# Order of the VectorE work at the end of the expert loop: the last output pairs and the additions of the late chunks

A Trainium2 kernel in raw Bass, reviewed for correctness before it was run.

## The reference

~~~python
import numpy as np
import jax
import jax.numpy as jnp
def _softmax(x, axis=-1):
    return jax.nn.softmax(x, axis=axis)
def _gelu(x):
    return jax.nn.gelu(x, approximate=True)
def _silu(x):
    return jax.nn.silu(x)
def _sigmoid(x):
    return jax.nn.sigmoid(x)
def _layernorm(x, axis=-1, eps=1e-05):
    m = jnp.mean(x, axis=axis, keepdims=True)
    v = jnp.var(x, axis=axis, keepdims=True)
    return (x - m) / jnp.sqrt(v + eps)
def _scatter_add(tgt, idx, src, axis=0):
    return tgt.at[idx].add(src)
def _segment_sum(src, seg, n):
    return jax.ops.segment_sum(src, seg, n)
kernel_name = 'mk_seq_preln_d1_jaxref_r8_c82277'
def setup_inputs(seed: int=0):
    np.random.seed(seed)
    _w = jnp.asarray
    def _L0_attn_setup():
        import jax, jax.numpy as jnp
        import numpy as np
        D_ATT_IN = 128
        NUM_HEADS = 16
        D_Q = 64
        D_V = 64
        D_MODEL = 128
        def _trunc_normal(key, shape, std):
            return jax.random.truncated_normal(key, -3.0, 3.0, shape, dtype=jnp.float32) * std
        key = jax.random.key(seed)
        k_x, k_q, k_k, k_v, k_o = jax.random.split(key, 5)
        def init_w(k, out_f, in_f):
            s = np.sqrt(2.0 / (in_f + out_f))
            return _trunc_normal(k, (out_f, in_f), s)
        return {'in_features': jax.random.normal(k_x, (4, 256, D_ATT_IN), dtype=jnp.float32), 'w_q': init_w(k_q, NUM_HEADS * D_Q, D_ATT_IN), 'w_k': init_w(k_k, NUM_HEADS * D_Q, D_ATT_IN), 'w_v': init_w(k_v, NUM_HEADS * D_V, D_ATT_IN), 'w_o': init_w(k_o, D_MODEL, NUM_HEADS * D_V)}
    _L0_attn_in = _L0_attn_setup()
    def _L0_ffn_setup():
        import jax, jax.numpy as jnp
        import numpy as np
        E, K, D, H = (8, 2, 128, 256)
        B, S = (1, 128)
        def _grouped_swiglu(x_sorted, counts, w1, w2, w3):
            if hasattr(jax.lax, 'ragged_dot'):
                gs = counts.astype(jnp.int32)
                h = jax.nn.silu(jax.lax.ragged_dot(x_sorted, w1, gs)) * jax.lax.ragged_dot(x_sorted, w3, gs)
                return jax.lax.ragged_dot(h, w2, gs)
            pos = jnp.arange(x_sorted.shape[0])
            eid = jnp.searchsorted(jnp.cumsum(counts), pos, side='right')
            out = jnp.zeros((x_sorted.shape[0], w2.shape[-1]), x_sorted.dtype)
            for e in range(w1.shape[0]):
                xm = jnp.where((eid == e)[:, None], x_sorted, 0.0)
                he = jax.nn.silu(xm @ w1[e]) * (xm @ w3[e])
                out = out + he @ w2[e]
            return out
        key = jax.random.key(seed)
        k0, k1, k2, k3, k4 = jax.random.split(key, 5)
        sD = 1.0 / np.sqrt(D)
        sH = 1.0 / np.sqrt(H)
        return {'hidden_states': jax.random.normal(k0, (B, S, D), jnp.float32), 'gate_w': jax.random.normal(k1, (E, D), jnp.float32) * sD, 'w1': jax.random.normal(k2, (E, D, H), jnp.float32) * sD, 'w2': jax.random.normal(k3, (E, H, D), jnp.float32) * sH, 'w3': jax.random.normal(k4, (E, D, H), jnp.float32) * sD}
    _L0_ffn_in = _L0_ffn_setup()
    _d = {'L0_attn_in_features': _L0_attn_in['in_features'], 'L0_attn_w_q': _L0_attn_in['w_q'], 'L0_attn_w_k': _L0_attn_in['w_k'], 'L0_attn_w_v': _L0_attn_in['w_v'], 'L0_attn_w_o': _L0_attn_in['w_o'], 'L0_ffn_gate_w': _L0_ffn_in['gate_w'], 'L0_ffn_w1': _L0_ffn_in['w1'], 'L0_ffn_w2': _L0_ffn_in['w2'], 'L0_ffn_w3': _L0_ffn_in['w3']}
    _x0 = _d['L0_attn_in_features']
    _d['L0_attn_in_features'] = jax.random.normal(jax.random.fold_in(jax.random.key(seed), 1), (4, 1024, 128), dtype=_x0.dtype)
    del _x0
    return _d
def reference(L0_attn_in_features, L0_attn_w_q, L0_attn_w_k, L0_attn_w_v, L0_attn_w_o, L0_ffn_gate_w, L0_ffn_w1, L0_ffn_w2, L0_ffn_w3):
    def _L0_attn_ref(in_features, w_q, w_k, w_v, w_o):
        import jax, jax.numpy as jnp
        import numpy as np
        D_ATT_IN = 128
        NUM_HEADS = 16
        D_Q = 64
        D_V = 64
        D_MODEL = 128
        def _trunc_normal(key, shape, std):
            return jax.random.truncated_normal(key, -3.0, 3.0, shape, dtype=jnp.float32) * std
        q = jnp.einsum('oi,bsi->bso', w_q, in_features)
        k = jnp.einsum('oi,bsi->bso', w_k, in_features)
        v = jnp.einsum('oi,bsi->bso', w_v, in_features)
        s = in_features.shape[-2]
        scores = jnp.einsum('bqd,bkd->bqk', q, k) / jnp.sqrt(jnp.asarray(k.shape[-1], q.dtype))
        causal = jnp.tril(jnp.ones((s, s), dtype=bool))
        scores = jnp.where(causal[None, :, :], scores, -jnp.inf)
        att = jax.nn.softmax(scores, axis=-1)
        ctx = jnp.einsum('bqk,bkd->bqd', att, v)
        return jnp.einsum('oi,bsi->bso', w_o, ctx)
    def _L0_ffn_ref(hidden_states, gate_w, w1, w2, w3):
        import jax, jax.numpy as jnp
        import numpy as np
        E, K, D, H = (8, 2, 128, 256)
        B, S = (1, 128)
        def _grouped_swiglu(x_sorted, counts, w1, w2, w3):
            if hasattr(jax.lax, 'ragged_dot'):
                gs = counts.astype(jnp.int32)
                h = jax.nn.silu(jax.lax.ragged_dot(x_sorted, w1, gs)) * jax.lax.ragged_dot(x_sorted, w3, gs)
                return jax.lax.ragged_dot(h, w2, gs)
            pos = jnp.arange(x_sorted.shape[0])
            eid = jnp.searchsorted(jnp.cumsum(counts), pos, side='right')
            out = jnp.zeros((x_sorted.shape[0], w2.shape[-1]), x_sorted.dtype)
            for e in range(w1.shape[0]):
                xm = jnp.where((eid == e)[:, None], x_sorted, 0.0)
                he = jax.nn.silu(xm @ w1[e]) * (xm @ w3[e])
                out = out + he @ w2[e]
            return out
        x = hidden_states.reshape(-1, D)
        N = x.shape[0]
        scores = jax.nn.softmax(x @ gate_w.T, axis=-1)
        top_scores, sel = jax.lax.top_k(scores, K)
        sel_flat = sel.T.reshape(-1)
        scores_flat = top_scores.T.reshape(-1)
        order = jnp.argsort(sel_flat, stable=True)
        tok_sorted = order % N
        scores_sorted = scores_flat[order]
        counts = jnp.bincount(sel_flat, length=E)
        x_sorted = x[tok_sorted]
        y = _grouped_swiglu(x_sorted, counts, w1, w2, w3)
        weighted = y * scores_sorted[:, None]
        out = jnp.zeros((N, D), x.dtype).at[tok_sorted].add(weighted)
        return out.reshape(hidden_states.shape)
    x = L0_attn_in_features
    x = x + _L0_attn_ref(_layernorm(x, axis=-1), L0_attn_w_q, L0_attn_w_k, L0_attn_w_v, L0_attn_w_o)
    x = x + _L0_ffn_ref(_layernorm(x, axis=-1), L0_ffn_gate_w, L0_ffn_w1, L0_ffn_w2, L0_ffn_w3)
    return x
_drawn_inputs = setup_inputs
def setup_inputs(seed=0):
    import zlib
    import numpy as np
    out = dict(_drawn_inputs(seed))
    spreads = {}
    factors = {}
    for name, (base, spread) in spreads.items():
        noise = np.random.default_rng([zlib.crc32(name.encode()), seed]).standard_normal(out[name].shape)
        drawn = base * np.exp(spread * noise) if base else spread * noise
        out[name] = jnp.asarray(drawn.astype(out[name].dtype))
    for name, factor in factors.items():
        out[name] = (out[name] * factor).astype(out[name].dtype)
    return out
~~~

## The kernel before

This version passed the check below.

Parts that the change does not touch are left out, as marked.

~~~python
from contextlib import ExitStack
import numpy as np
import concourse.bass as bass
from concourse import mybir
P = 128
B, S, D = 4, 1024, 128
E, H, K = 8, 256, 2
F_ATT = 1024
EPS = 1e-5
N_TOK = B * S
QT = S // P
N_TILES = B * QT
HALF_QT = QT // 2
ORDER = list(range(HALF_QT))
for _b in range(B):
    for _i in range(HALF_QT):
        late = [_b * QT + HALF_QT + _i]
        early = [(_b + 1) * QT + _i] if _b + 1 < B else []
        ORDER += late + early
assert sorted(ORDER) == list(range(N_TILES))
FC = F_ATT // P
GROUPS = [(a, 4) for a in range(0, N_TILES, 4)]
MOST = max(n for _, n in GROUPS)
NG = len(GROUPS)
ROWS_RING = 16
DMAS = (4, 5)
GROUPS_OF = {a + n: gr for gr, (a, n) in enumerate(GROUPS) for n in range(GROUPS[gr][1])}
ROW = D + 4
VG = D + E
COL_DEST, COL_W = D, D + 1
STRETCH = N_TOK + P
LANES = 8
OUT_LANES = 2 * LANES
MOST_TILES = (K * N_TOK + E * (P - 1)) // P
NT = MOST_TILES
LISTED = -(-NT // LANES) * LANES
SPARE = LISTED - K * N_TOK // P
HALF = 4
ROWS_HALF = K * P * sum(n for _, n in GROUPS[:HALF + 1])
NT0 = (ROWS_HALF - E * (P - 1)) // P // LANES * LANES
NEAR = 16
FAR, LATER = 6, 63
SOWN = 3
LEVELS = (HALF, FAR, len(GROUPS) - 1, len(GROUPS) - 1)
SEG = len(LEVELS) * E
# ... lines 46 to 49 left out
N_PARTS = 5
REST_AT = [8, 9, 10, 12, 14, 16, 18]
M0 = NT0 // LANES
XS_ROWS = E * STRETCH + SPARE * P
YB_ROWS = K * N_TOK + (E + SPARE) * P
MASK = -3.0e38
IN_RANGE = "counts add up to K * N_TOK, and the expert number of a list entry is clamped to E - 1"
WIDE = H // P * D
SET = 2 * H
LIST0 = 4
RING, AHEAD = 4, 3
LEAD, LAG = 4, 3
FIN = 4
SOW_LAG = 5
STORED = (K * P * (N_TILES - SOWN) + E * (P - 1)) // P
BY_PE = NT - STORED
NF = N_TILES // FIN
ZF = 3
CHUNKS = [(0, 2), (4, 4), (6, 4), (12, 4), (14, 4), (20, 4), (22, 4), (28, 2)]
N_EARLY, N_LATER = 5, 7
FETCH_AT = [66, 67, 68, 69, 70]
ADD_AT = [59, 61, 62, 64, 65]
REST_OF = (STORED // OUT_LANES, STORED % OUT_LANES)
# ... lines 73 to 76 left out
XT_LEAD, TV_LEAD, S_LEAD = 3, 2, 1
STAT1_GROUP, STAT1_EARLY = 4, 12
WARM, WARM_ON = 5, 8
NORM1_LEAD, NORM1_BY_DVE = 4, 8
PV_LAG, X1_LAG, NORM2_LAG = 1, 2, 3
ROUTE_LAG, RANK_LAG, WEIGH_LAG = 2, 3, 4
def build(nc, x, w_q, w_k, w_v, w_o, gate_w, w1, w2, w3, out):
    f32, bf16 = mybir.dt.float32, mybir.dt.bfloat16
    i32, u32 = mybir.dt.int32, mybir.dt.uint32
    ALU, ACT, AX = mybir.AluOpType, mybir.ActivationFunctionType, mybir.AxisListType
    ds = bass.ds
    xs = nc.dram_tensor("expert_rows", (XS_ROWS, ROW), f32, kind="Internal").ap()
    yb = nc.dram_tensor("choice_rows", (YB_ROWS, D), f32, kind="Internal").ap()
    ctx = ExitStack()
    with ctx:
        def sb(name, shape, dt=f32):
            return ctx.enter_context(nc.sbuf_tensor(name, shape, dt))
        def pb(name):
            return ctx.enter_context(nc.psum_tensor(name, [P, 512], f32))
        def sem(name):
            return ctx.enter_context(nc.semaphore(name))
        three = sb("three", [P, K + 1, N_TILES, VG])
        X = three[:, 0, :, :]
        done = sb("done", [P, N_EARLY, FIN, D])
        W = sb("W", [P, E * SET])
        We = W[:, :].rearrange("p (e c) -> p e c", e=E)
# ... lines 103 to 117 left out
        XX = sb("XX", [P, N_TILES, P])
        TL = three[:, 1:, :, :].rearrange("p k t c -> p (k t c)")[:, 0:N_TILES * (P + VG)].rearrange(
# ... lines 120 to 125 left out
        PT = sb("PT", [P, 2, S])
        woT = PT[:, 0, 0:FC * P].rearrange("p (c q) -> p c q", c=FC)
        MT = PT[:, 1, 0:P]
# ... lines 129 to 142 left out
        NL = len(LEVELS)
# ... lines 144 to 163 left out
        pS = [ctx.enter_context(nc.psum_tensor(f"scores{i}", [P, 1024], f32)) for i in range(2)]
# ... lines 165 to 196 left out
        sum2, last0, last1 = sem("sum2"), sem("last0"), sem("last1")
        assert NF - N_EARLY == LAG
        yf_in = [sem(f"yf_in{c}") for c in range(NF)]
        sum0, sum1, out_done = sem("sum0"), sem("sum1"), sem("out_done")
        N_DESTS = 2 + (NF - 2) // 2
        N_CONST, N_PADS, M_TILES = 6, 12 + K * N_DESTS, LISTED // LANES
# ... lines 203 to 230 left out
        RANKS = pM[:, 0:(MOST + 2) * E]
        LAST_SLOT = N_TILES - 1 + LANES
        LAST_WIDE = N_TILES - HALF_QT
        assert RANK_LAG <= LANES
        assert BY_PE <= len(pick) and STORED // OUT_LANES == (NT - 1) // OUT_LANES
        LAST = NF - 1
        yv = yb[0:K * N_TOK, :].rearrange("(k c p i) d -> p k c i d", k=K, c=NF, i=FIN)
# ... lines 238 to 241 left out
        PAIR = [0, 1, 7, 0, 1, 7, 6, 0]
        LAST_TURN = NT - LEAD
        ACC = [bank[7], bank[6]]
# ... lines 245 to 250 left out
        def pair_before(t):
            return next((n for n in range(t - 1, -1, -1) if pair_bank(n) == pair_bank(t)), None)
        assert pair_bank(LAST_TURN - 1) == 6 and pair_bank(LAST_TURN - 2) == 7 and STORED >= LAST_TURN - LAG
        assert all(pair_before(t) == t - RING for t in range(LANES, LAST_TURN + 1))
        def stores_in(eng, t0, t1):
# ... lines 256 to 258 left out
        def fetch_last(eng, k):
            eng.dma_start(yf[:, LAST - N_EARLY, k, :, :], yv[:, k, LAST, :, :]).then_inc(yf_in[LAST], 16)
        def write_last(eng, h):
            n, z = pieces(LAST)[h]
            eng.wait_ge(last1, h + 1)
            eng.dma_start(ov[:, n:n + z, :], X[:, n:n + z, 0:D]).then_inc(out_done, 16)
        block = ctx.enter_context(nc.Block())
        @block.sync
        def _(sp):
# ... lines 268 to 290 left out
            for k in range(K):
                sp.dma_start(yv[:, k, LAST, :, :], padrows[:, 0:FIN, 0:D]).then_inc(y_zero, 16)
            def load(m, pads=(), between=False):
                _, firsts = nc.values_load_multi_w_load_instructions(
                    row0[0:1, ds(m * LANES, LANES)], engines=[sp.engine], min_val=0, max_val=XS_ROWS - P,
                    skip_runtime_bounds_check_because=IN_RANGE)
                for j, r in enumerate(firsts):
                    if isinstance(m, int) and m * LANES + j >= NT:
                        break
                    if not isinstance(m, int) or m >= 1:
# ... lines 301 to 322 left out
            def fetch(c):
                for k in range(K):
                    if c < N_EARLY:
                        for n, z in pieces(c):
                            i = 0 if n == CHUNKS[c][0] else 2
                            sp.dma_start(three[:, 1 + k, n:n + z, 0:D], yv[:, k, c, i:i + z, :]).then_inc(yf_in[c], 16)
                    else:
                        sp.dma_start(yf[:, c - N_EARLY, k, :, :], yv[:, k, c, :, :]).then_inc(yf_in[c], 16)
            def write(c):
                sp.wait_ge(sum0, c + 1)
# ... lines 333 to 344 left out
            for m in range(FETCH_AT[0] // LANES, M_TILES):
                load(m, between=True)
            for c in range(N_EARLY):
                write(c)
            stores_in(sp, 0, LATER)
            for c in range(N_EARLY, LAST):
                fetch(c)
            stores_in(sp, LATER, STORED)
# ... lines 353 to 356 left out
        def _(pool):
# ... lines 358 to 386 left out
            def routing_constants():
                for k in range(K):
                    D_ = dests[:, :, k].bitcast(u32)
# ... lines 390 to 400 left out
                for to in (stretch0[:, :], stretchb[:, 0, :]):
                    nc.gpsimd.iota(to, [[STRETCH, E]], base=0, channel_multiplier=0,
                                   allow_small_or_imprecise_dtypes=True).then_inc(pads_rdy, 1)
                nc.gpsimd.iota(place_of_tok[:, :, :], [[1, SOWN], [FIN, P]], base=LAST * FIN * P + FIN - SOWN, channel_multiplier=0,
                               allow_small_or_imprecise_dtypes=True).then_inc(pads_rdy, 1)
                nc.gpsimd.iota(iotat[:, :], [[1, LISTED]], base=0, channel_multiplier=0,
# ... lines 407 to 419 left out
            def store(r, q):
                pool.wait_ge(y_rdy, r * OUT_LANES + q + 1)
                if not isinstance(r, int):
                    pool.sem_inc(held, 1)
                    pool.wait_ge(step_mm, r * OUT_LANES + q + 2 + LAG)
                    pool.sem_inc(held, 1)
                nc.gpsimd.indirect_dma_start(
# ... lines 427 to 481 left out
        def _(pe):
# ... lines 483 to 523 left out
            def ranks(gr):
# ... lines 525 to 530 left out
                R_ = RANKS[:, 0:n * E].rearrange("p (a e) -> p a e", a=n)
# ... lines 532 to 611 left out
            def pair(m, j, w):
# ... lines 613 to 615 left out
                if static and used is None:
                    pe.wait_ge(*((xT_rdy, 2 * t + 2) if t < 2 else (x1_rdy, N_TILES - 1) if b is pO else (place_rdy, NG)))
                elif static and used < LAG:
                    pe.wait_ge(xT_rdy, used + LEAD + 1)
                else:
                    pe.wait_ge(y_rdy, used - LAG + 1)
                if not static or t < LAST_TURN:
                    n = (j + LEAD) % LANES
                    pe.wait_ge(xt_in[n], 16 * (m + (j + LEAD) // LANES + 1))
                    i = nc.tensor.transpose(b[:, 0:P], xt[:, n, 0:D], identf[:, :])
                if not static or t >= LAG:
                    pe.wait_ge(g_rdy, t - LAG + 1)
                    for c in range(H // P):
                        i = mm(b[:, P:P + D], g[:, (j - LAG) % RING, c * P:(c + 1) * P], w2_sb[:, ds(w + c * D, D)],
                               start=c == 0, stop=c == H // P - 1)
                i.then_inc(step_mm, 1)
# ... lines 632 to 636 left out
            def step(m, j, w):
# ... lines 638 to 640 left out
                if m_is_0 and has_xx(N_TILES + j):
                    transposes(N_TILES + j)
                pair(m, j, w[LIST0 + j - LAG])
                if static and t >= STORED + SOW_LAG:
                    sow(t - SOW_LAG)
# ... lines 646 to 684 left out
            w = weights_of(M_TILES - 1)
            for j in range(NT - (M_TILES - 1) * LANES):
                step(M_TILES - 1, j, w)
            for t in range(NT - LAG, NT):
                pair(*divmod(t + LAG, LANES), w[LIST0 + t % LANES])
                if t - 2 >= STORED:
                    sow(t - 2)
            sow(NT - 2)
            sow(NT - 1)
        @block.scalar
        def _(act):
# ... lines 696 to 736 left out
            for s in range(-XT_LEAD, LAST_SLOT + 1):
# ... lines 738 to 745 left out
                if s >= N_TILES:
                    stage(*divmod(s - N_TILES + AHEAD, LANES), w[s - N_TILES + AHEAD])
                    silu(0, s - N_TILES)
                if s == -XT_LEAD:
# ... lines 750 to 784 left out
            w = weights_of(M_TILES - 1, LANES - AHEAD)
            last = NT - (M_TILES - 1) * LANES
            for j in range(last):
                if j + AHEAD < last:
# ... lines 789 to 791 left out
            fetch_last(act, 1)
            for c in range(N_EARLY, N_LATER):
                act.wait_ge(sum1, c + 1)
                for n, z in pieces(c):
# ... lines 796 to 798 left out
        def _(dve):
# ... lines 800 to 981 left out
                elif part == 3:
                    jumps(NT1, segments, base)
                elif part == 4:
                    experts_of(t, segments)
                elif part == 5:
                    jumped(t, segments)
                else:
                    for n in range(1, NL):
                        link(v.scalar_tensor_tensor(
                            out=e_of[:, t], in0=past[:, :].rearrange("p (t e) -> p t e", e=SEG)[:, :, n * E - 1],
                            scalar=float(-E), in1=e_of[:, t], op0=ALU.mult, op1=ALU.add))
                    places_of(t, base)
            def out_head(h):
                dve.wait_ge(head_mm, h + 1)
                v.tensor_copy(xT[:, 2 * h:2 * h + 2, :],
                              bank[h][:, 0:2 * P].rearrange("p (n c) -> p n c", n=2)).then_inc(xT_rdy, 2)
            def keep_places(r, q):
                if not isinstance(r, int) or r >= 1:
                    dve.wait_ge(y_out[q], 16 * r)
                v.tensor_copy(ycol[:, q, :], xt[:, q % LANES, COL_DEST:COL_W + 1]).then_inc(ycol_rdy, 1)
            def out_pair(r, q):
                t = r * OUT_LANES + q
                b = bank[pair_bank(t if isinstance(r, int) else OUT_LANES + q % RING)]
                dve.wait_ge(step_mm, t + 1)
                if not isinstance(r, int) or t < LAST_TURN:
                    v.tensor_copy(xT[:, (q + LEAD) % RING, :], b[:, 0:P]).then_inc(xT_rdy, 1)
                    keep_places(r + (q + LEAD) // OUT_LANES, (q + LEAD) % OUT_LANES)
                if not isinstance(r, int) or t >= LAG:
                    n = (q - LAG) % OUT_LANES
                    v.tensor_scalar(ysb[:, n, :], b[:, P:P + D], ycol[:, n, 1:2], None, ALU.mult).then_inc(y_rdy, 1)
            def gated(m, j):
                dve.wait_ge(sil_rdy, m * LANES + j + 1)
                v.tensor_tensor(g[:, j % RING, :], sil[:, j % RING, :], bank[2 + j % RING][:, H:2 * H],
                                ALU.mult).then_inc(g_rdy, 1)
            def low_places():
                q = STORED % OUT_LANES
                dve.wait_ge(ycol_rdy, NT)
                v.tensor_scalar(lowi[:, :], ycol[:, q:q + BY_PE, 0].bitcast(u32), N_TOK - 1, None,
                                ALU.bitwise_and).then_inc(low_rdy, 1)
                dve.wait_ge(low_rdy, 1)
                v.tensor_copy(lowf[:, :], lowi[:, :]).then_inc(lowf_rdy, 1)
            def picks(t):
                n = t - STORED
                dve.wait_ge(lowf_rdy, 1)
                v.tensor_scalar(pick[n], place_of_tok[:, :, :].rearrange("p i q -> p (i q)"), lowf[:, n:n + 1], None,
                                ALU.is_equal).then_inc(pick_rdy, 1)
            def tile_step(r, q):
                def of(q):
                    return r * (OUT_LANES // LANES) + q // LANES, q % LANES
                out_pair(r, q)
                gated(*of(q))
            def statistics(u0):
                for u in range(u0, u0 + STAT1_GROUP):
                    stats1(u)
                for u in range(u0, u0 + STAT1_GROUP):
                    aggregate1(u)
                variance1(u0)
            dve.wait_ge(gw_in, 16)
            v.tensor_reduce(gsum[:, :], gw_sb[:, :], AX.X, ALU.add).then_inc(gsum_rdy, 1)
            dve.wait_ge(gsum_rdy, 1)
            v.tensor_scalar(gmean[:, :], gsum[:, :], 1.0 / D, None, ALU.mult).then_inc(gmean_rdy, 1)
            dve.wait_ge(gmean_rdy, 1)
            v.tensor_scalar(gwc[:, :], gw_sb[:, :], gmean[:, 0:1], None, ALU.subtract).then_inc(gwc_rdy, 1)
            dve.wait_ge(gwT_mm, 1)
            v.tensor_copy(M_sb[:, VG:], pO[:, 0:E]).then_inc(gwT_rdy, 1)
            dve.wait_ge(woT_mm, FC // 2)
            v.tensor_copy(woT[:, 0:FC // 2, :].rearrange("p c q -> p (c q)"), pT[0][:, :]).then_inc(woT_lo_rdy, 1)
            dve.wait_ge(x_head, 16)
            statistics(0)
            for u in range(NORM1_LEAD):
                norm1(u)
            spread1(0)
            dve.wait_ge(MG_mm, 1)
            v.tensor_copy(M_sb[:, P:VG], pO[:, 0:E]).then_inc(MG_rdy, 1)
            dve.wait_ge(x_next, 32)
            statistics(STAT1_GROUP)
            maximum(0)
            spread1(STAT1_GROUP)
            norm1(STAT1_GROUP)
            norm1(STAT1_GROUP + 1)
            for s in range(0, N_TILES):
                u1, u2 = s + STAT1_EARLY, s - X1_LAG
                seen = [] if s == 0 else [u1 - 1, u1] if s == 1 else [u1] if is_tile(u1) else []
                if s == ROUTE_LAG:
                    dve.wait_ge(pads_rdy, N_PADS)
                if s == 1:
                    dve.wait_ge(x_tail, 32)
                if u1 < N_TILES and token_tile(u1) == (B - 1) * QT:
                    dve.wait_ge(x_far, 16)
                if s == X1_LAG:
                    inverses(0)
                for u in seen:
                    stats1(u)
                if is_tile(u2):
                    attend(u2)
                for u in seen:
                    aggregate1(u)
                if is_tile(u2):
                    stats2(u2)
                if is_tile(s + 1 + NORM1_LEAD) and (s + 1 + NORM1_LEAD) % STAT1_GROUP == 0:
                    shift1(s + 1 + NORM1_LEAD)
                    spread1(s + 1 + NORM1_LEAD)
                if is_tile(u2):
                    aggregate2(u2)
                if is_tile(s + S_LEAD):
                    maximum(s + S_LEAD)
                if s == 0:
                    norm1(STAT1_GROUP + 2)
                    norm1(STAT1_GROUP + 3)
                    dve.wait_ge(x_mid, 32)
                    statistics(2 * STAT1_GROUP)
                if is_tile(u1) and u1 % STAT1_GROUP == STAT1_GROUP - 1:
                    variance1(u1 - STAT1_GROUP + 1)
                if is_tile(u2):
                    variance2(u2)
                if is_tile(s - NORM2_LAG):
                    norm2(s - NORM2_LAG)
                if group_at(s, RANK_LAG) is not None:
                    spread(group_at(s, RANK_LAG))
                if is_tile(s - ROUTE_LAG):
                    top_values(s - ROUTE_LAG)
                if u2 % 2 == 1 and 0 < u2 < N_TILES - X1_LAG - 1:
                    inverses(u2 + 1)
                if is_tile(s - ROUTE_LAG):
                    top_experts(s - ROUTE_LAG)
                if group_at(s, ROUTE_LAG) is not None:
                    route(group_at(s, ROUTE_LAG))
                if group_at(s, RANK_LAG) is not None:
                    places(group_at(s, RANK_LAG))
                    place_rows(group_at(s, RANK_LAG))
                if group_at(s, WEIGH_LAG) is not None:
                    weigh_rows(group_at(s, WEIGH_LAG))
                part = s - (GROUPS[HALF][0] + GROUPS[HALF][1] - 1 + RANK_LAG)
                if 0 <= part < N_PARTS:
                    list_full(part)
            def end_of(u):
                if u % 2 == 0:
                    inverses(u)
                attend(u)
                stats2(u)
                aggregate2(u)
                variance2(u)
            u, gr = N_TILES - 1, NG - 1
            end_of(u - 1)
            for h in range(2):
                out_head(h)
                for n in range(2):
                    keep_places(0, 2 * h + n)
            norm2(u - 2)
            top_values(u - 1)
            top_experts(u - 1)
            end_of(u)
            top_values(u)
            top_experts(u)
            route(gr)
            tile_step(0, 0)
            norm2(u - 1)
            tile_step(0, 1)
            norm2(u)
            spread(gr)
            tile_step(0, 2)
            places(gr)
            place_rows(gr)
            tile_step(0, 3)
            weigh_rows(gr)
            for j in range(4, LANES):
                tile_step(0, j)
            pairs = X[:, :, 0:D].rearrange("p (n t) d -> p n t d", t=2)
            def add_choice(c, k):
                a, apart = CHUNKS[c]
                Xc = pairs[:, a // 2:a // 2 + apart // 2 + 1:apart // 2, :, :]
                if k == 0:
                    dve.wait_ge(yf_in[c], 16 * K)
                else:
                    dve.wait_ge(sum0, c + 1)
                v.tensor_tensor(Xc, Xc, yf[:, c - N_EARLY, k, :, :].rearrange("p (n t) d -> p n t d", t=2),
                                ALU.add).then_inc([sum0, sum1][k], 1)
            def add_both(c, h):
                a, apart = CHUNKS[c]
                n = a + h * apart
                dve.wait_ge(yf_in[c], 16 * K * len(pieces(c)))
                v.tensor_reduce(done[:, c, 2 * h:2 * h + 2, :], three[:, :, n:n + 2, 0:D].rearrange("p k t d -> p t d k"), AX.X,
                                ALU.add).then_inc([sum0, sum1][h], 1)
            for t in range(LANES, OUT_LANES + LAG):
                tile_step(0, t)
                if t in REST_AT:
                    list_rest(REST_AT.index(t))
            with dve.Fori(1, (NT0 + NEAR) // OUT_LANES) as r:
                for q in range(LAG, OUT_LANES + LAG):
                    tile_step(r, q)
            for t in range(NT0 + NEAR + LAG, NT):
                tile_step(t // OUT_LANES, t % OUT_LANES)
                for k in range(K):
                    if t - k in ADD_AT:
                        add_both(ADD_AT.index(t - k), k)
                if t == NT - LEAD - 1:
                    low_places()
                for n in range(2):
                    if STORED <= STORED + 2 * (t - NT + LEAD) + n < NT:
                        picks(STORED + 2 * (t - NT + LEAD) + n)
            out_pair(*divmod(NT, OUT_LANES))
            add_choice(N_EARLY, 0)
            out_pair(*divmod(NT + 1, OUT_LANES))
            add_choice(N_EARLY, 1)
            out_pair(*divmod(NT + 2, OUT_LANES))
            for k in range(K):
                add_choice(N_EARLY + 1, k)
            n1 = N_TILES - SOWN
            dve.wait_ge(sown_mm, 1)
            for i in range(SOWN - 2):
                v.tensor_tensor(X[:, n1 + i, 0:D], X[:, n1 + i, 0:D], ACC[0][:, i * D:(i + 1) * D],
                                ALU.add).then_inc(sum2, 1)
            v.tensor_tensor(X[:, N_TILES - 2:, 0:D], X[:, N_TILES - 2:, 0:D],
                            ACC[1][:, 0:2 * D].rearrange("p (n d) -> p n d", d=D), ALU.add).then_inc(sum2, 1)
            dve.wait_ge(yf_in[LAST], 16 * K)
            for h, (n, z) in enumerate(pieces(LAST)):
                at = n - CHUNKS[LAST][0]
                dve.wait_ge(sum2, min(SOWN - 2, 1) if h == 0 else SOWN - 1)
                v.tensor_tensor(X[:, n:n + z, 0:D], X[:, n:n + z, 0:D], yf[:, LAST - N_EARLY, 0, at:at + z, :],
                                ALU.add).then_inc(last0, 1)
                dve.wait_ge(last0, h + 1)
                v.tensor_tensor(X[:, n:n + z, 0:D], X[:, n:n + z, 0:D], yf[:, LAST - N_EARLY, 1, at:at + z, :],
                                ALU.add).then_inc(last1, 1)
_INS = ["L0_attn_in_features", "L0_attn_w_q", "L0_attn_w_k", "L0_attn_w_v", "L0_attn_w_o",
        "L0_ffn_gate_w", "L0_ffn_w1", "L0_ffn_w2", "L0_ffn_w3"]
_OUT = (B, S, D)
def kernel(**inputs):
    import concourse.bacc as bacc
    from concourse.bass_utils import run_bass_kernel_spmd
    nc = bacc.Bacc("TRN2", target_bir_lowering=False, num_devices=1)
    arrays, args = {}, []
    for name in _INS:
        a = np.ascontiguousarray(inputs[name])
        arrays[name] = a
        args.append(nc.dram_tensor(name, a.shape, mybir.dt.from_np(a.dtype), kind="ExternalInput").ap())
    out = nc.dram_tensor("out", _OUT, mybir.dt.float32, kind="ExternalOutput").ap()
    build(nc, *args, out)
    result = run_bass_kernel_spmd(nc, [arrays], core_ids=[0])
    return result.results[0]["out"]
~~~

## The change

After the last full tile step, VectorE still has three expert outputs to scale out of PSUM, and two chunks of rows whose two expert choices must be added to the residual. The change drains the three `out_pair` calls back to back and then runs the additions for chunks 5 and 6 in one loop. TensorE gets its last scaled rows without VectorE first waiting on the fetches of chunk 5. The hand-interleaved sequence becomes two plain loops.

~~~diff
--- before.py
+++ after.py
@@ -1178,15 +1178,13 @@
                     low_places()
                 for n in range(2):
                     if STORED <= STORED + 2 * (t - NT + LEAD) + n < NT:
                         picks(STORED + 2 * (t - NT + LEAD) + n)
-            out_pair(*divmod(NT, OUT_LANES))
-            add_choice(N_EARLY, 0)
-            out_pair(*divmod(NT + 1, OUT_LANES))
-            add_choice(N_EARLY, 1)
-            out_pair(*divmod(NT + 2, OUT_LANES))
-            for k in range(K):
-                add_choice(N_EARLY + 1, k)
+            for t in range(NT, NT + LAG):
+                out_pair(*divmod(t, OUT_LANES))
+            for c in range(N_EARLY, LAST):
+                for k in range(K):
+                    add_choice(c, k)
             n1 = N_TILES - SOWN
             dve.wait_ge(sown_mm, 1)
             for i in range(SOWN - 2):
                 v.tensor_tensor(X[:, n1 + i, 0:D], X[:, n1 + i, 0:D], ACC[0][:, i * D:(i + 1) * D],
~~~

## The check

The check is the build for the chip, then a run in the instruction-level simulator with its race detector on. The run must end, and the outputs must be finite and agree with the reference within bounds. The ways it can end:

A. it passes
B. a data race: two accesses to the same memory (SBUF, PSUM or DRAM) that nothing orders, a PSUM bank conflict among them
C. a semaphore race: a wait that different increments can meet, or an increment or clear that is not ordered with a wait and can change what the wait sees
D. deadlock or hang: instructions wait on each other for ever, whether the build finds the cycle, the simulator stops, or the run times out
E. NaN or inf turns up in an output or on the way
F. wrong values: finite, but they differ from the reference by more than the check allows
G. a read of memory that was never written or still holds another tile's data, or an access out of bounds
H. the build refuses the kernel: no space, an operand or instruction that the hardware rules do not allow, or a check of the builder such as low-precision accumulation
I. the chip stops the program with an error

## The review, before the run

**Same calls, other order.** `LAG` is 3 and `NT` is (8192 + 1016) // 128 = 71, so `range(NT, NT + LAG)` gives `out_pair` for 71, 72 and 73, as before. `NF` is 8 and `LAST` is 7, so `range(N_EARLY, LAST)` gives chunks 5 and 6, each with k = 0 and 1. The old code issued the same four `add_choice` calls in the same relative order. Only program order between the two kinds of call moves.

**Deadlock, the first risk.** The additions now all wait behind `dve.wait_ge(step_mm, t + 1)` for 72, 73 and 74.
- TensorE's `pair` for these steps waits on `g_rdy` up to 71. The last `gated` ran in `tile_step` for t = 70, before the changed lines.
- It also waits on `y_rdy` for the previous user of its bank. That is an earlier `out_pair`, which VectorE now reaches sooner or at the same point.
- Between these pairs TensorE runs `sow(t - 2)`. After pair 71 it sows tile 66, after pair 72 tile 67, and after pair 73 tile 68. The scaled rows for these come from `out_pair` 69, 70 and 71, so each is issued before the `out_pair` that waits on the next step.
- `sow(NT - 2)` and `sow(NT - 1)` need `out_pair` 72 and 73, which now come before every late addition.
- No visible TensorE wait names `sum0` or `sum1`.

**Fetches for chunks 5 and 6.** `add_choice` waits on `yf_in[c]` at 32, from two DMAs of 16. SP issues them after `stores_in(sp, 0, LATER)` with `LATER` = 63. `STORED` is 8440 // 128 = 65. Even the last stored tile, 64, has its `y_rdy` from `out_pair(67)`, which belongs to an earlier loop. Neither the stores nor the fetches need the moved code.

**Semaphore counts.** `add_both` leaves `sum0` and `sum1` at 5. `add_choice(5, 0)` makes `sum0` 6 and `add_choice(5, 1)` waits for 6. Chunk 6 does the same with 7. ScalarE's `act.wait_ge(sum1, c + 1)` sees 6 and 7 in order. All these increments come from VectorE in program order. `y_rdy` still rises in tile order to 71.

**Lost ordering edges.** `out_pair(72)` and `out_pair(73)` no longer follow the waits on `yf_in[5]` and `sum0`. They write `ysb` slots 5 and 6, whose earlier readers were the stores of tiles 53 and 54. `keep_places` already waited for those through `y_out[q]` at 64. They read `ycol`, covered by `dve.wait_ge(ycol_rdy, NT)` in `low_places` at t = 66. Nothing they touch was guarded by the moved additions.

**Buffers of the additions.** `yf` slots 0 and 1 are each fetched once here, and the last chunk has slot 2. A later read therefore meets no new writer. Chunk 5 is X tiles 20, 21, 24 and 25, and chunk 6 is 22, 23, 26 and 27. The sown adds touch 29 to 31 and the last chunk 28 to 31, so they are disjoint. The read-after-write on X between k = 0 and k = 1 keeps its `sum0` wait, which the Trainium skill's VectorE page says is needed even on one engine.

**PSUM.** Each of these three `out_pair` calls reads its bank after `step_mm`, and TensorE reuses that bank only after `y_rdy`. The sown sums lie in banks 7 and 6. The assert fixes those as the banks of pairs 65 and 66, drained long before. `add_choice` touches no PSUM, and `sown_mm` is still awaited before ACC is read.

**Shapes, numerics, build.** Operands and the order of the two additions per element are unchanged, so the results are the same bits. The new loop variables shadow nothing used later. The assert `NF - N_EARLY == LAG` still holds, 3 against 3.

**Least trusted place.** The bodies of `sow`, `pair_bank` and the storage behind `yf` are not shown. A hidden wait in `sow` on a late addition would be needed to break this order. The ACC banks and `ysb` give no reason for one.

A 95%, B 1.5%, C 0.5%, D 1.5%, E 0.3%, F 0.6%, G 0.3%, H 0.2%, I 0.1%.

Forecast: A.

## The result

The version passed the check. It also gave the right result on a Trainium2 chip.

## An earlier try

An earlier version of this change deadlocked:

~~~text
DeadlockException: Deadlock detected!
simulate(): machine quiescent with 7 timeline(s) still parked — deadlock:
  core 0 I-3291: parked on SemWait { wait: SyncWait { sync_type: semaphore, id: 213, ant_name: Some("y_rdy"), wait_mode: sem_ge_imm, wait_value: Some(71), wait_reg: None }, receive_overhead_ns: 12 }
  core 0 I-4178: parked on SemWait { wait: SyncWait { sync_type: semaphore, id: 221, ant_name: Some("last1"), wait_mode: sem_ge_imm, wait_value: Some(2), wait_reg: None }, receive_overhead_ns: 4 }
  core 0 I-5731: parked on SemWait { wait: SyncWait { sync_type: semaphore, id: 218, ant_name: Some("sown_mm"), wait_mode: sem_ge_imm, wait_value: Some(1), wait_reg: None }, receive_overhead_ns: 7 }
  core 0 I-5732: parked on DeviceAcquire { device: Engine { engine: DVE, component: WAIT_STAGE }, role: OTHER, parts: DeviceParts { mask: 65535, mode: 0 } }
  core 0 I-5734: parked on DeviceAcquire { device: Engine { engine: DVE, component: WAIT_STAGE }, role: OTHER, parts: DeviceParts { mask: 65535, mode: 0 } }
[cut]
~~~

From that version to this one:

~~~diff
--- before.py
+++ after.py
@@ -1173,19 +1173,19 @@
                 tile_step(t // OUT_LANES, t % OUT_LANES)
                 for k in range(K):
                     if t - k in ADD_AT:
                         add_both(ADD_AT.index(t - k), k)
                 if t == NT - LEAD - 1:
                     low_places()
                 for n in range(2):
                     if STORED <= STORED + 2 * (t - NT + LEAD) + n < NT:
                         picks(STORED + 2 * (t - NT + LEAD) + n)
-            for t in range(NT, NT + LAG - 1):
+            for t in range(NT, NT + LAG):
                 out_pair(*divmod(t, OUT_LANES))
             for c in range(N_EARLY, LAST):
                 for k in range(K):
                     add_choice(c, k)
             n1 = N_TILES - SOWN
             dve.wait_ge(sown_mm, 1)
             for i in range(SOWN - 2):
                 v.tensor_tensor(X[:, n1 + i, 0:D], X[:, n1 + i, 0:D], ACC[0][:, i * D:(i + 1) * D],
                                 ALU.add).then_inc(sum2, 1)
~~~

## Why

**The count of scaled tiles decides it.** `out_pair` raises `y_rdy` once for every t of at least `LAG`, which is 3. The loop `for t in range(NT, NT + LAG):` covers 71, 72 and 73, so the calls with t from 3 to 73 give 71 increments, one per tile 0 to 70. Tile 70, the last, is scaled only by `out_pair` with t = 73.

**The earlier try shows the slip.** It had `range(NT, NT + LAG - 1)`, so it ran t = 71 and 72 and stopped `y_rdy` at 70. In VectorE's code order, `out_pair` for 72 comes first, then the late additions, then `dve.wait_ge(sown_mm, 1)`. No `out_pair` follows. The printed part of the report has one wait for `y_rdy` at 71 and one for `sown_mm` at 1, with two more instructions queued at VectorE's wait stage.

A wait for 71 is a wait for tile 70. Pool's stores should not be that waiter: with `STORED` = 65 they cover tiles below 65 and so wait for at most 65, though the lines that call them are left out. The likely waiter is TensorE's last sown tile, `sow(NT - 1)`, which comes after all its pairs. The body of `sow` is left out, so this is read from the number and not from its lines.

VectorE stands at `sown_mm` with no later instruction that could raise `y_rdy`. The missing increment is the root; it is not a cycle that another order of the same calls would undo. The wait for `last1` at 2 is downstream. `last1` is raised only after the `sown_mm` wait, and it matches `write_last` with h = 1. The one difference between the two versions is the bound of this loop, and the second one passes.

**Moving the additions back does not starve TensorE.** TensorE's tail runs pair 71, sow 66, pair 72, sow 67, pair 73, sow 68, 69, 70. Tile n is scaled by `out_pair` with t = n + 3. Before VectorE waits on the step of pair 72 it has issued 71, which covers tiles up to 68. Sow 69 and 70 need `out_pair` 72 and 73, and these come before any late addition. If the additions had moved behind the `sown_mm` wait instead, the shown lines give no cycle either, but that is not run.

**Moving them back does not starve the fetches.** `add_choice` waits for `yf_in[c]` at 32. Sync issues those fetches after `stores_in(sp, 0, LATER)`, and all stored tiles are below 65. Tile 64 is scaled by t = 67 in the loop before.

**The residual keeps its order.** For each chunk, k = 0 raises `sum0` and k = 1 waits `sum0` at c + 1, so 6 and 7 here. The Trainium skill's VectorE page says program order alone does not make such a read-after-write safe. The wait is inside `add_choice`, so the loop kept it. Without it a race would be expected; not run.

**The rows to write out.** `act.wait_ge(sum1, c + 1)` waits for 6 and then 7, and these still stand for chunks 5 and 6, because the chunks still come in the order 5, 6.

**What is not settled.** The bodies of `sow` and `pair_bank` and the wait values inside `stores_in` are left out. No timing is shown, so whether the new order is faster is not known.

## On a chip

This version also gave the right result on a Trainium2 chip, as the stated result says. No run shown varies the DMA timing, so the other interleavings rest on the semaphore waits in the code.

## The review in hindsight

The forecast was right. The deciding step was the review's first paragraph together with its deadlock section: the loop bound was worked out to 71, 72 and 73, and `sow(NT - 1)` was tied to `out_pair` 73, "which now come before every late addition". That is the exact increment the earlier try lacked, and the review's semaphore count has `y_rdy` rising "in tile order to 71".

One step was looser than it reads. The PSUM paragraph says the assert fixes banks 7 and 6 as those of pairs 65 and 66, "drained long before". The assert does fix those two, but it does not say which banks pairs 68 to 73 use, and the visible assert on `pair_before` stops at `LAST_TURN`, which is 67. The run passed with its race detector on, so this did not bear on the result.

## What to carry to other kernels

When the drain of a software pipeline is rewritten as a loop, count the increments of its completion semaphore over prologue, body and tail, and compare the total with the largest wait on any engine. Here one trip fewer left `y_rdy` at 70 against a wait for 71, and the kernel hung. When work is moved past waits, list for each wait which calls come before it in that engine's code order, and check that whoever must satisfy it needs nothing from the calls that now come after.
